# A change to a kernel

A Trainium2 kernel in raw Bass. Each change is traced through the code before it is run; then its result is given, and at the end why.

## The inputs

From the reference program:

~~~python
kernel_name = 'mk_gnn_preln_d2_gnn_r8_9c01ce'
~~~

The reference program's inputs, by name, type and shape:

~~~text
x: float32 [12500, 128]
src: int32 [212500]
dst: int32 [212500]
edge_attr_128: float32 [212500, 128]
edge_type_8: int32 [212500]
L0_gnn_W1: float32 [128, 128]
L0_gnn_b1: float32 [128]
L0_gnn_W2: float32 [128, 128]
L0_gnn_b2: float32 [128]
L1_gnn_basis1: float32 [4, 128, 128]
L1_gnn_comp1: float32 [8, 4]
L1_gnn_root1: float32 [128, 128]
L1_gnn_bias1: float32 [128]
L1_gnn_basis2: float32 [4, 128, 128]
L1_gnn_comp2: float32 [8, 4]
L1_gnn_root2: float32 [128, 128]
L1_gnn_bias2: float32 [128]
~~~

## The kernel

This version passes the check below. Parts that the changes do not touch are left out, as marked.

~~~python
from contextlib import ExitStack, contextmanager
import numpy as np
import concourse.bass as bass
from concourse import mybir
ALU = mybir.AluOpType
ACT = mybir.ActivationFunctionType
F32 = mybir.dt.float32
BF16 = mybir.dt.bfloat16
I32 = mybir.dt.int32
AX_X = mybir.AxisListType.X
P = 128
F = 128
# ... lines 13 to 67 left out
class Graph:
    def __init__(self, nc, ctx, N, E):
        self.N, self.E = N, E
        self.NBLK = -(-N // P)
        self.NBX = self.NBLK + 1
        self.NG = -(-(-(-E // GE)) // (2 * UNROLL)) * (2 * UNROLL)
        self.NT = self.NG * TG
        self.QP = self.NG // 4
        self.EQ = 4 * GE
        self.ELAST = E - (self.NG - 1) * GE
        self.NROWS = self.NBLK * P
        self.TRASH = self.NROWS
        assert 0 < self.ELAST <= GE and self.ELAST % TG == 0 and self.QP <= P
# ... lines 81 to 105 left out
        NBX, NT, NG = self.NBX, self.NT, self.NG
        self.xs = sb("xs", [P, NBX, F])
# ... lines 108 to 197 left out
def add_window(nc, dve, g, sums, window, s_pass, s_sum, entry, number, start=0):
# ... lines 199 to 201 left out
    for mask, at in ((g.mask_hi, b), (g.mask_lo, b + 1)):
        to = sums[:, bass.ds(at, 1), :].rearrange("p a r -> p (a r)")
        nc.vector.scalar_tensor_tensor(to, window, mask[:, bass.ds(entry, 1)], to, ALU.mult, ALU.add).then_inc(s_sum, 1)
# ... lines 205 to 215 left out
def prepare(nc, g, so, x, src, dst, edge_type, W1, b1, W2, b2, basis, comp, root, bias):
    N, E, NG, NBLK, NBX, QP, EQ = g.N, g.E, g.NG, g.NBLK, g.NBX, g.QP, g.EQ
    CB = 3
# ... lines 219 to 223 left out
    PART = NCH // 3
    WIDE = (QP - 1) // 32 * 32
    PIECES = 3 if WIDE else 2
    bounds = [0, PART * CB, 2 * PART * CB, NBX]
# ... lines 228 to 233 left out
    with ExitStack() as ctx:
# ... lines 235 to 238 left out
        wide = [sb(f"ids{k}", [P, EQ], I32) for k in range(3)]
        ids = [wide[k][0:QP, :] for k in range(3)]
        idf = [ids[k].bitcast(F32) for k in range(3)]
        spare = sb("spare", [P, max(EQ, g.NT)], I32)
        idt = spare[0:QP, 0:EQ]
        parts = sb("parts", [QP, 2, EQ], BF16)
        span = sb("span", [QP, 2, 4])
# ... lines 246 to 250 left out
        off_i = sb("off_i", [P, NG], I32)
        widest = sb("widest", [P, 1])
        fits = sb("fits", [P, 2])
        done_i = sb("done_i", [P, NG], I32)
        done_f = done_i[:, :].bitcast(F32)
        part_i = sb("part_i", [P, 1], I32)
        iota_i = sb("iota_i", [P, R], I32)
        pow2_i = sb("pow2_i", [P, 1], I32)
        dst_i = spare[:, 0:g.NT]
        scaled = sb("scaled", [F, F])
        digits = [wide[1][:, 0:EQ // 2].bitcast(BF16)[:, k * NTA:(k + 1) * NTA] for k in range(2)]
        pick = wide[1][:, EQ // 2:].bitcast(F32)
        one_hi = [wide[0][:, :].bitcast(BF16)[:, k * SLAB * DIG:(k + 1) * SLAB * DIG] for k in range(2)]
        one_lo = [spare[:, :].bitcast(BF16)[:, k * SLAB * LOW:(k + 1) * SLAB * LOW] for k in range(2)]
        bin_i = sb("bin_i", [P, P], I32)
        part_j = sb("part_j", [P, 2], I32)
        part_f = sb("part_f", [P, 2])
        bin_hi = sb("bin_hi", [P, P])
        bin_lo = sb("bin_lo", [P, P])
        agree = sb("agree", [P, DIG // 2 * LOW])
        agree_hi = sb("agree_hi", [P, P])
        before = sb("before", [P, P])
        upto = sb("upto", [P, P])
        by_bin = sb("by_bin", [P, DIG // 2 * LOW])
        sums8 = sb("sums8", [P, LOW])
        hist = sb("hist", [P, 1])
        end = sb("end", [P, 1])
        room = spare[:, SLAB * LOW:]
        ended = room[:, 0:NMAIN // 2].bitcast(BF16)
        fix_i = [room[:, NMAIN // 2 + k * P:NMAIN // 2 + k * P + NFIX] for k in range(2)]
        fix_f = room[:, NMAIN // 2 + 2 * P:NMAIN // 2 + 2 * P + NFIX].bitcast(F32)
        hist_b = room[:, NMAIN // 2 + 3 * P:NMAIN // 2 + 4 * P].bitcast(F32)
        assert SLAB * LOW + NMAIN // 2 + 4 * P <= EQ
        two_p = sb("two_p", [P, 1])
        neglog = sb("neglog", [P, P])
        b2b = sb("b2b", [P, F])
        bsum = sb("bsum", [P, F])
        bpart = [sb(f"bpart{k}", [P, F], BF16) for k in range(3)]
        basis_sb = [sb(f"basis_sb{k}", [F, NBASIS, F]) for k in range(2)]
        comp_sb = [sb(f"comp_sb{k}", [P, R * NBASIS]) for k in range(2)]
        bn = sb("bn", [P, NBX, 6])
        bn_tmp = sb("bn_tmp", [P, NBX])
        h = [sb(f"h{k}", [P, CB, F]) for k in range(NH)]
        rest = [sb(f"rest{k}", [P, CB, F]) for k in range(NR)]
        split = [sb(f"split{k}", [P, CB, 3, F], BF16) for k in range(NSP)]
        s_binned = sem("p_binned")
        s_counted = sem("p_counted")
        s_pads = sem("p_pads")
        s_x = [sem(f"p_x{k}") for k in range(3)]
        s_ids = [sem(f"p_ids{k}") for k in range(3)]
        s_idf = sem("p_idf")
        s_col_tr = sem("p_col_tr")
        s_col = sem("p_col")
        s_wrel = sem("p_wrel")
        s_weights = sem("p_weights")
        s_iota = sem("p_iota")
        s_chain = sem("p_chain")
        s_parts = sem("p_parts")
        s_rows = sem("p_rows")
        s_last = sem("p_last")
        s_span = sem("p_span")
        s_span_out = sem("p_span_out")
        s_span_in = sem("p_span_in")
        s_neglog = sem("p_neglog")
        s_bsum = sem("p_bsum")
        s_bn = sem("p_bn")
        s_norm = sem("p_norm")
        s_std = sem("p_std")
        s_h = sem("p_h")
        s_part1 = sem("p_part1")
        s_rest1 = sem("p_rest1")
        s_part2 = sem("p_part2")
        s_part3 = sem("p_part3")
        s_split_out = [sem(f"p_split_out{k}") for k in range(NSP)]
        x_rest = N - (NBLK - 1) * P
        x_main = x[0:(NBLK - 1) * P, :].rearrange("(b p) f -> p b f", p=P)
        ids_in = (dst, src, edge_type)
        block = ctx.enter_context(nc.Block())
        @block.sync
        def _(sp):
# ... lines 331 to 342 stand in the diff
                sp.dma_start(g.split_dram[c * CB * P:(c + 1) * CB * P, :].rearrange("(b p) f -> p b f", p=P),
                             split[k][:, :, :, :].rearrange("p b k f -> p b (k f)")).then_inc(s_split_out[k], 16)
            def store_rows():
                sp.wait_ge(s_parts, 1)
                for half in range(2):
                    for s in range(4):
                        sp.dma_start(g.rows_dram[:, half, :].rearrange("(q s) e -> q s e", s=4)[:, s, :],
                                     parts[:, half, s * GE:(s + 1) * GE]).then_inc(s_rows, 16)
            sp.wait_ge(s_ids[1], 16 * PIECES)
            sp.dma_start(g.last_dram.rearrange("(a e) -> a e", a=1), ids[1][QP - 1:QP, EQ - GE:EQ]).then_inc(s_last, 16)
            sp.wait_ge(s_span, 2)
            for k in range(2):
                sp.dma_start(g.span_dram[k, :].rearrange("(q s) -> q s", s=4), span[:, k, :]).then_inc(s_span_out, 16)
            sp.wait_ge(s_span_out, 32)
            sp.dma_start(span_b[:, :, :], g.span_dram.partition_broadcast(P)).then_inc(s_span_in, 16)
            for c in range(PART):
                store(c)
            store_rows()
            for c in range(PART, NCH):
                store(c)
            sp.wait_ge(s_rows, 8 * 16)
            for k in range(NSP):
                sp.wait_ge(s_split_out[k], 16 * len(range(k, NCH, NSP)))
        @block.gpsimd
        def _(pool):
            nc.gpsimd.memset(g.ident[:, :], 0.0).then_inc(s_iota, 1)
            pool.wait_ge(s_iota, 1)
            nc.gpsimd.affine_select(out=g.ident[:, :], in_=g.ident[:, :], compare_op=ALU.not_equal, fill=1.0,
                                    base=0, pattern=[[-1, P]], channel_multiplier=1).then_inc(s_iota, 1)
            nc.gpsimd.iota(part_i[:, :], [[0, 1]], base=0, channel_multiplier=1).then_inc(s_iota, 1)
            nc.gpsimd.iota(iota_i[:, :], [[1, R]], base=0, channel_multiplier=0).then_inc(s_iota, 1)
            nc.gpsimd.iota(first_i[:, :], [[P, NG]], base=0, channel_multiplier=0).then_inc(s_iota, 1)
            nc.gpsimd.iota(done_i[:, :], [[1, NG // 4], [0, 4]], base=1 - SETTLE // 4, channel_multiplier=0).then_inc(s_iota, 1)
            nc.gpsimd.iota(bin_i[:, :], [[1, P]], base=0, channel_multiplier=0).then_inc(s_iota, 1)
            nc.gpsimd.iota(so.unit_row[:, 0:NMAIN], [[UNIT, NMAIN]], base=0, channel_multiplier=0).then_inc(s_iota, 1)
            pool.wait_ge(s_weights, 16 * 12)
            chain = Chain(pool, s_wrel)
            for k in range(2):
                for r in range(R):
                    w = g.wrel[k][:, r * F:(r + 1) * F]
                    for b in range(NBASIS):
                        c = r * NBASIS + b
                        chain(nc.gpsimd.tensor_scalar(scaled[:, :] if b else w, basis_sb[k][:, b, :], comp_sb[k][:, c:c + 1], None, ALU.mult))
                        if b:
# ... lines 387 to 397 stand in the diff
            act.dma_start(g.b1c[:, :], b1.rearrange("(f a) -> f a", a=1)).then_inc(s_weights, 16)
            for k in range(2):
                act.dma_start(comp_sb[k][:, :], comp[k].rearrange("r b -> (r b)").partition_broadcast(P)).then_inc(s_weights, 16)
                act.dma_start(basis_sb[k][:, :, :], basis[k].rearrange("b i o -> i b o")).then_inc(s_weights, 16)
                act.dma_start(g.wroot[k][:, :], root[k]).then_inc(s_weights, 16)
                act.dma_start(g.biasb[k][:, :], bias[k].partition_broadcast(P)).then_inc(s_weights, 16)
            def columns(turn):
                col = (g.dstcol, g.srccol, g.etcol)[turn]
                for s in range(4):
                    act.wait_ge(s_col_tr, turn * 4 + s + 1)
                    nc.scalar.activation(col[:, :].rearrange("p (q s j) -> p s j q", s=4, j=TG)[:, s],
                                         g.bank[s][:, 0:TG * QP].rearrange("p (j q) -> p j q", j=TG), ACT.Copy).then_inc(s_col, 1)
            def deviation(k):
                rstd = g.rstd[:, bounds[k]:bounds[k + 1]]
                act.wait_ge(s_norm, 2 * k + 1)
                nc.scalar.activation(rstd, rstd, ACT.Sqrt, bias=g.eps[:, 0:1]).then_inc(s_std, 1)
            def second_part(c):
                act.wait_ge(s_rest1, c + 1)
                nc.scalar.activation(split[c % NSP][:, :, 1, :], rest[c % NR][:, :, :], ACT.Copy).then_inc(s_part2, 1)
            def split_chunk(c):
                need(act, s_rest1, c - NH + 1)
                for i in range(c * CB, c * CB + CB):
                    nc.scalar.activation(h[c % NH][:, i - c * CB, :], g.xs[:, i, :], ACT.Relu,
                                         bias=g.shift[:, i:i + 1], scale=g.rstd[:, i:i + 1]).then_inc(s_h, 1)
                act.wait_ge(s_h, c * CB + CB)
                need(act, s_split_out[c % NSP], c // NSP * 16)
                nc.scalar.activation(split[c % NSP][:, :, 0, :], h[c % NH][:, :, :], ACT.Copy).then_inc(s_part1, 1)
# ... lines 425 to 432 stand in the diff
                    split_chunk(c)
                    if c == 2 * PART + 3:
                        columns(2)
                    if k < 2 and c == bounds[k + 1] // CB - 3:
                        deviation(k + 1)
            for c in range(NCH - LAG, NCH):
                second_part(c)
        @block.tensor
        def _(pe):
            pe.wait_ge(s_iota, 8)
            def turn_ids(k):
                pe.wait_ge(s_idf, k + 1)
                for s in range(4):
                    need(pe, s_col, k * 4 + s - 3)
                    for j in range(TG):
                        ins = nc.tensor.transpose(g.bank[s][:, j * QP:(j + 1) * QP],
# ... lines 449 to 458 stand in the diff
                for c in range(0, count, 8):
                    ins = nc.tensor.matmul(joint, one_hi[n % 2][:, c * DIG:(c + 8) * DIG], one_lo[n % 2][:, c * LOW:(c + 8) * LOW],
                                           start=n == 0 and c == 0, stop=n == len(slabs) - 1 and c == count - 8)
                ins.then_inc(s_counted, 1)
            turn_ids(2)
            pe.wait_ge(s_binned, len(slabs) + 1)
            for b in range(LOW):
                ins = nc.tensor.matmul(totals, pick[:, b * P:(b + 1) * P], sums8[:, b:b + 1], start=b == 0, stop=b == LOW - 1)
            ins.then_inc(s_counted, 1)
            pe.wait_ge(s_binned, len(slabs) + 2)
            nc.tensor.matmul(g.bank[6][:, 0:P], hist_b, before[:, :], start=True, stop=True)
            nc.tensor.matmul(ends, upto[:, :], hist[:, :], start=True, stop=True).then_inc(s_counted, 1)
            pe.wait_ge(s_binned, len(slabs) + 3)
            nc.tensor.matmul(g.bank[7][:, 0:NMAIN], g.ones3[:, :], ended, start=True, stop=True).then_inc(s_counted, 1)
        @block.vector
        def _(dve):
            chain = Chain(dve, s_chain)
            v = nc.vector
            v.memset(g.xs[:, NBLK - 1:NBX, :], 0.0).then_inc(s_pads, 1)
            v.memset(ids[0][WIDE:QP, :], PAD_DST).then_inc(s_pads, 1)
            v.memset(ids[1][WIDE:QP, :], g.TRASH).then_inc(s_pads, 1)
            v.memset(ids[2][WIDE:QP, :], R).then_inc(s_pads, 1)
            chain(v.memset(so.zeros[:, :], 0.0))
            chain(v.memset(neglog[:, :], -LOG2))
            chain(v.memset(g.eps[:, :], EPS))
            def to_floats(k):
                if k == 0:
                    dve.wait_ge(s_parts, 1)
                if k == 1:
                    dve.wait_ge(s_last, 16)
                dve.wait_ge(s_ids[k], 16 * PIECES)
                v.tensor_copy(idf[k], ids[k]).then_inc(s_idf, 1)
            def group_spans():
                by_group = [ap.rearrange("q (s e) -> q s e", s=4) for ap in (idf[0], idt.bitcast(F32))]
                dve.wait_ge(s_idf, 1)
                v.tensor_reduce(span[:, 0, :], by_group[0], AX_X, ALU.min).then_inc(s_span, 1)
                chain(v.scalar_tensor_tensor(by_group[1], by_group[0], float(PAD_DST), by_group[0], ALU.is_lt, ALU.mult))
                v.tensor_reduce(span[:, 1, :], by_group[1], AX_X, ALU.max).then_inc(s_span, 1)
            def dst_parts():
                dve.wait_ge(s_ids[0], 16 * PIECES)
                chain(v.tensor_scalar(idt, ids[0], 7, None, ALU.arith_shift_right))
                chain(v.tensor_copy(parts[:, 0, :], idt))
                chain(v.tensor_scalar(idt, ids[0], P - 1, None, ALU.bitwise_and))
                v.tensor_copy(parts[:, 1, :], idt).then_inc(s_parts, 1)
            def moments(k):
                dve.wait_ge(s_x[k], 32 if k == 2 else 16)
                for b in range(bounds[k], bounds[k + 1]):
                    v.bn_stats(bn[:, b, :], g.xs[:, b, :]).then_inc(s_bn, 1)
            def variance(k):
                dve.wait_ge(s_bn, bounds[k + 1])
                norm_stats(nc, chain, g, bn, bn_tmp, slice(bounds[k], bounds[k + 1]))
                v.engine_nop().then_inc(s_norm, 1)
            def scales(k):
                dve.wait_ge(s_std, k + 1)
                norm_scale(nc, chain, g, slice(bounds[k], bounds[k + 1]))
                v.engine_nop().then_inc(s_norm, 1)
            def third_part(c):
                dve.wait_ge(s_part2, c + 1)
                v.tensor_tensor(split[c % NSP][:, :, 2, :], rest[c % NR][:, :, :], split[c % NSP][:, :, 1, :],
                                ALU.subtract).then_inc(s_part3, 1)
            def split_chunks(c0, c1):
                for c in range(c0, c1):
                    need(dve, s_part3, c - NR + 1)
                    dve.wait_ge(s_part1, c + 1)
                    v.tensor_tensor(rest[c % NR][:, :, :], h[c % NH][:, :, :], split[c % NSP][:, :, 0, :],
                                    ALU.subtract).then_inc(s_rest1, 1)
                    if c >= LAG:
                        third_part(c - LAG)
            def constants():
                dve.wait_ge(s_iota, 8)
                chain(v.tensor_copy(g.part[:, :], part_i[:, :]))
                chain(v.tensor_copy(g.iota_c[:, :, :], bin_i[:, :].unsqueeze(2).to_broadcast([P, P, TG])))
                chain(v.tensor_copy(g.iota_r[:, :], iota_i[:, :]))
                chain(v.tensor_copy(first, first_i[:, :]))
                chain(v.tensor_scalar(g.trash_row[:, :], g.part[:, :], float(g.TRASH + 1), None, ALU.add))
            def low_bits():
                dve.wait_ge(s_col, 4)
                chain(v.tensor_copy(dst_i, g.dstcol[:, :]))
                chain(v.tensor_scalar(dst_i, dst_i, P - 1, None, ALU.bitwise_and))
                chain(v.tensor_copy(g.local16[:, :], dst_i))
# ... lines 539 to 570 left out
            def same_partition():
                blk = so.src_blk[:, :].rearrange("p (g j) -> p g j", j=TG)
                to = so.within[:, :].rearrange("p (g j) -> p g j", j=TG)
                chain(v.memset(to[:, :, 0], 0.0))
                for j in range(1, TG):
                    chain(v.tensor_tensor(to[:, :, j], blk[:, :, j], blk[:, :, 0], ALU.is_equal))
                    for k in range(1, j):
                        chain(v.tensor_tensor(off_f[:, 0:g.NA], blk[:, :, j], blk[:, :, k], ALU.is_equal))
                        chain(v.tensor_tensor(to[:, :, j], to[:, :, j], off_f[:, 0:g.NA], ALU.add))
            def count_slabs(n0, n1):
                for n in range(n0, min(n1, len(slabs))):
                    c0, count = slabs[n]
                    need(dve, s_counted, n - 1)
                    for to, size, digit in ((one_hi[n % 2], DIG, digits[0]), (one_lo[n % 2], LOW, digits[1])):
                        ins = v.tensor_tensor(to[:, 0:count * size].rearrange("p (c d) -> p c d", d=size),
                                              g.iota_c[:, 0:size, 0].unsqueeze(1).to_broadcast([P, count, size]),
                                              digit[:, c0:c0 + count].unsqueeze(2).to_broadcast([P, count, size]), ALU.is_equal)
                    ins.then_inc(s_binned, 1)
            def bin_sums():
                dve.wait_ge(s_counted, len(slabs))
                chain(v.tensor_tensor(by_bin[:, :], g.bank[5][:, 0:DIG // 2 * LOW], agree[:, :], ALU.mult))
                chain(v.tensor_reduce(sums8[:, :], by_bin[:, :].rearrange("p (i b) -> p b i", b=LOW), AX_X, ALU.add))
            def histogram():
                dve.wait_ge(s_counted, len(slabs) + 1)
                chain(v.tensor_copy(hist[:, :], g.bank[5][:, 64:65]))
                v.tensor_copy(hist_b, hist[:, :].to_broadcast([P, P])).then_inc(s_binned, 1)
            def unit_ends():
                dve.wait_ge(s_counted, len(slabs) + 2)
                chain(v.tensor_copy(end[:, :], g.bank[5][:, 65:66]))
                v.tensor_scalar(ended, so.unit_row[:, 0:NMAIN], end[:, 0:1], None, ALU.is_ge).then_inc(s_binned, 1)
            def fix_units():
                row, up = fix_i[0], fix_i[1]
                to_row, to_blk, to_off = so.unit_row[:, NMAIN:], so.unit_blk[:, NMAIN:], so.unit_off[:, NMAIN:]
                chain(v.tensor_copy(row, g.bank[6][:, 0:NFIX]))
                chain(v.tensor_scalar(up, row, UNIT - 1, None, ALU.add))
                chain(v.tensor_scalar(up, up, -UNIT, None, ALU.bitwise_and))
                chain(v.tensor_scalar(row, row, -2, None, ALU.bitwise_and))
                chain(v.tensor_scalar(to_row, row, g.NA * GE - UNIT, None, ALU.min))
                chain(v.tensor_tensor(up, up, to_row, ALU.subtract))
                chain(v.tensor_copy(fix_f, up))
                chain(v.tensor_scalar(fix_f, fix_f, two_p[:, 0:1], None, ALU.is_gt))
                chain(v.tensor_scalar(to_off, so.iota_f[:, 0:NFIX], -float(P), BIG, ALU.mult, ALU.add))
                chain(v.tensor_tensor(to_off, to_off, fix_f, ALU.mult))
                chain(v.tensor_scalar(to_off, to_off, -BIG, None, ALU.add))
                chain(v.tensor_scalar(to_blk, bin_i[:, 0:NFIX], NBX - 1, None, ALU.min))
            def main_units():
                dve.wait_ge(s_counted, len(slabs) + 3)
                chain(v.tensor_copy(so.unit_blk[:, 0:NMAIN], g.bank[7][:, 0:NMAIN]))
                chain(v.tensor_scalar(so.unit_off[:, 0:NMAIN], g.bank[7][:, 0:NMAIN], -float(P), None, ALU.mult))
            def duplicates():
                chain(v.tensor_scalar(pow2_i[:, :], g.part[:, :], -float(1 << 23), 190.0 * (1 << 23), ALU.mult, ALU.add))
                chain(v.tensor_copy(g.pow2[:, :].bitcast(I32), pow2_i[:, :]))
                chain(v.tensor_scalar(g.dup_above[:, :], pow2_i[:, :].bitcast(F32), 2.5, None, ALU.mult))
                v.memset(g.cnt[:, :, :], 0.0)
                v.memset(g.zero16[:, :], 0.0)
                v.memset(g.ones3[:, :], 1.0)
                chain(v.memset(g.bias3[:, :], 0.0))
                chain(v.memset(g.coef[0:2, :], 1.0))
                chain(v.memset(g.coef[0:1, :], float(P)))
            def group_bases():
                dve.wait_ge(s_span_in, 16)
                chain(v.tensor_tensor(off_f[:, :], span_b[:, 1, :], span_b[:, 0, :], ALU.subtract))
                chain(v.reduce_max(widest[:, :], off_f[:, :], AX_X))
                chain(v.tensor_scalar(fits[:, 0:1], widest[:, :], float(P), None, ALU.is_lt))
                chain(v.tensor_tensor(g.base_f[:, :], span_b[:, 0, :], first, ALU.subtract))
                chain(v.scalar_tensor_tensor(g.base_f[:, :], g.base_f[:, :], fits[:, 0:1], first, ALU.mult, ALU.add))
                chain(v.tensor_copy(g.base[:, :], g.base_f[:, :]))
            def group_blocks():
                chain(v.tensor_scalar(g.blk[:, :], g.base[:, :], 7, None, ALU.arith_shift_right))
                chain(v.tensor_scalar(off_i[:, :], g.base[:, :], P - 1, None, ALU.bitwise_and))
                chain(v.tensor_copy(blk_f[:, :], g.blk[:, :]))
                chain(v.tensor_copy(off_f[:, :], off_i[:, :]))
                chain(v.tensor_copy(done_f, done_i[:, :]))
                chain(v.tensor_tensor(done_f, done_f, blk_f[:, :], ALU.subtract))
                chain(v.reduce_max(widest[:, :], done_f, AX_X))
            def group_masks():
                chain(v.tensor_scalar(fits[:, 1:2], widest[:, :], 0.0, fits[:, 0:1], ALU.is_le, ALU.mult))
                chain(v.tensor_scalar(g.mask_hi[:, :], off_f[:, :], g.part[:, 0:1], None, ALU.is_le))
                chain(v.tensor_scalar(g.mask_lo[:, :], g.mask_hi[:, :], -1.0, 1.0, ALU.mult, ALU.add))
                chain(v.tensor_scalar(g.neg_nid[:, :], g.base_f[:, :], g.part[:, 0:1], -1.0, ALU.add, ALU.mult))
                chain(v.tensor_scalar(blk_f[:, :], blk_f[:, :], float(P), g.part[:, 0:1], ALU.mult, ALU.add))
                chain(v.scalar_tensor_tensor(g.nid_res[:, :], g.mask_lo[:, :], float(P), blk_f[:, :], ALU.mult, ALU.add))
                chain(v.tensor_copy(g.ctl[:, :], fits[:, :]))
            def wanted():
                chain(v.tensor_scalar(off_f[:, :], g.neg_nid[:, :], -1.0, None, ALU.mult))
                chain(v.tensor_copy(off_i[:, :], off_f[:, :]))
                chain(v.tensor_scalar(off_i[:, :], off_i[:, :], P - 1, None, ALU.bitwise_and))
                chain(v.tensor_copy(g.want[:, :], off_i[:, :]))
            def biases():
                dve.wait_ge(s_bsum, 1)
                chain(v.tensor_tensor(bsum[:, :], g.bank[4][:, 0:F], b2b[:, :], ALU.add))
                for k in range(3):
                    chain(v.tensor_copy(bpart[k][:, :], bsum[:, :]))
                    chain(v.tensor_tensor(bsum[:, :], bsum[:, :], bpart[k][:, :], ALU.subtract))
                    for j in range(TG):
                        chain(v.tensor_copy(g.bias3[32 * k:32 * k + 1, j * F:(j + 1) * F], bpart[k][32 * k:32 * k + 1, :]))
# ... lines 667 to 675 stand in the diff
            chain(v.tensor_scalar(g.neg_b1[:, :], g.b1c[:, :], -1.0, None, ALU.mult))
            split_chunks(0, 2)
            moments(1)
            split_chunks(2, 3)
            variance(1)
            split_chunks(3, 4)
            constants()
            split_chunks(4, 5)
            low_bits()
            split_chunks(5, 6)
            source_blocks()
            split_chunks(6, 8)
            count_slabs(0, 2)
            split_chunks(8, 9)
            bin_constants()
            split_chunks(9, PART)
            scales(1)
            split_chunks(PART, PART + 1)
            count_slabs(2, 4)
            split_chunks(PART + 1, PART + 2)
            moments(2)
            split_chunks(PART + 2, PART + 3)
            variance(2)
            bin_masks()
            split_chunks(PART + 3, PART + 4)
            count_slabs(4, 6)
            split_chunks(PART + 4, PART + 5)
            count_slabs(6, len(slabs))
            split_chunks(PART + 5, PART + 6)
            to_floats(2)
            bin_sums()
            split_chunks(PART + 6, PART + 7)
            bin_picks()
            split_chunks(PART + 7, PART + 8)
            duplicates()
            split_chunks(PART + 8, PART + 9)
            group_bases()
            split_chunks(PART + 9, 2 * PART)
            scales(2)
            split_chunks(2 * PART, 2 * PART + 1)
            histogram()
            split_chunks(2 * PART + 1, 2 * PART + 2)
            group_blocks()
            unit_ends()
            split_chunks(2 * PART + 2, 2 * PART + 4)
            group_masks()
            split_chunks(2 * PART + 4, 2 * PART + 5)
            fix_units()
            split_chunks(2 * PART + 5, 2 * PART + 6)
            wanted()
            main_units()
            split_chunks(2 * PART + 6, 2 * PART + 7)
            same_partition()
            split_chunks(2 * PART + 7, 2 * PART + 9)
            biases()
            split_chunks(2 * PART + 9, NCH)
            for c in range(NCH - LAG, NCH):
                third_part(c)
def filter_layer(nc, g, so, edge_attr, src):
    N, E, NG, NA, NBX = g.N, g.E, g.NG, g.NA, g.NBX
    NE = 4
    NTO = 4
    NU = 4
    HALF = TG // 2
    with ExitStack() as ctx:
        def sb(name, shape, dt=F32):
            return ctx.enter_context(nc.sbuf_tensor(name, shape, dt))
        def sem(name):
            return nc.alloc_semaphore(name)
        edges = [sb(f"edges{k}", [P, TG, F]) for k in range(NE)]
        rows = [sb(f"rows{k}", [2, GE], BF16) for k in range(NE)]
        low = [sb(f"low{k}", [P, GE], BF16) for k in range(NE)]
        src_row = [sb(f"src_row{k}", [P, GE], I32) for k in range(2)]
        unit = [sb(f"unit{k}", [P, UNITS, UNIT // P, F + 1]) for k in range(NU)]
        unit_hot = [sb(f"unit_hot{k}", [P, UNITS, UNIT // P, P]) for k in range(2)]
        place = sb("place", [P, TG])
        win = [sb(f"win{k}", [P, 3 * F], BF16) for k in range(NE)]
        edges_t = [sb(f"edges_t{k}", [F, GE]) for k in range(2)]
        log1p = [sb(f"log1p{k}", [F, GE]) for k in range(2)]
        soft = [sb(f"soft{k}", [F, GE]) for k in range(2)]
# ... lines 756 to 810 left out
        def _(sp):
            def load_edges(s, k):
                need(sp, s_tr, s.at(NE - 1))
                if isinstance(s.i, int) and s.c == NG - 1 and g.ELAST < GE:
                    sp.dma_start(edges[k][0:g.ELAST // TG, :, :],
                                 edge_attr[(NG - 1) * GE:E, :].rearrange("(p j) f -> p j f", j=TG)).then_inc(s_edges[k], 16)
# ... lines 817 to 1059 left out
        def _(dve):
# ... lines 1061 to 1085 left out
            def message(s, to, lag, bank):
                v.tensor_tensor(to[:, :, 0:F], bank[:, :].rearrange("p (j f) -> p j f", j=TG),
# ... lines 1088 to 1120 left out
            def add_unit(b, m):
# ... lines 1122 to 1125 left out
                to = g.xs[:, bass.ds(at, 1), :].rearrange("p a f -> p (a f)")
                need(dve, s_added, b.at(lag) * UNITS + m)
                v.tensor_tensor(to, to, reduced[m], ALU.add).then_inc(s_added, 1)
# ... lines 1129 to 1240 left out
def make_table(nc, g, hacc):
    NBLK = g.NBLK
    HL = 2
    ML = HL + 2
    with ExitStack() as ctx:
# ... lines 1246 to 1270 left out
        s_x = sem("t_x")
# ... lines 1272 to 1289 left out
        def _(act):
            def step(s):
                if s.live(HL, NBLK):
# ... lines 1293 to 1295 left out
                    nc.scalar.activation(h[k][:, :], one(g.xs, s.at(HL)), ACT.Relu, bias=shift[k][:, 0:1],
# ... lines 1297 to 1330 left out
        def _(dve):
# ... lines 1332 to 1337 left out
            def step(s):
# ... lines 1339 to 1346 left out
                if s.live(0, NBLK):
                    need(dve, s_added, s.at(0) + 1)
                    v.tensor_tensor(one(g.xs, s.at(0)), one(g.xs, s.at(0)), added[k0][:, :], ALU.add).then_inc(s_x, 1)
# ... lines 1350 to 1352 left out
                if s.live(0, NBLK):
                    need(dve, s_x, s.at(0) + 1)
                    apart(dve, g.gate)
                    v.bn_stats(bn[k0][:, :], one(g.xs, s.at(0))).then_inc(s_bn, 1)
# ... lines 1357 to 1389 left out
def convolve(nc, g, hacc, which, out):
    NG = g.NG
    sums = hacc if which == 0 else g.xs
# ... lines 1393 to 1397 left out
    NBLK = g.NBLK
    TAIL = max(AHEAD + 4, OUT0 + 4 * (NBLK - 1) + 1 - NG) if weigh else AHEAD + 4
    HALF = R * F // 2
    with ExitStack() as ctx:
# ... lines 1402 to 1496 left out
        else:
            @block.sync
            def _(sp):
                rest = g.N - (NBLK - 1) * P
                def settled():
                    def store(t):
                        need(sp, s_sum, settled_sums(t))
                        sp.dma_start(out[bass.ds(t * P, P), :], one(g.xs, t)).then_inc(s_out, 16)
# ... lines 1505 to 1509 left out
                def finish():
# ... lines 1511 to 1516 left out
                    with sp.Fori(0, NBLK - 1) as t:
                        sp.dma_start(out[bass.ds(t * P, P), :], one(g.xs, t)).then_inc(s_out, 16)
                for_order(sp, g, settled, None, finish)
                need(sp, s_sum, 2 * NG)
                sp.dma_start(out[(NBLK - 1) * P:g.N, :], g.xs[0:rest, NBLK - 1, :]).then_inc(s_out, 16)
# ... lines 1522 to 1645 left out
        def _(dve):
# ... lines 1647 to 1662 left out
            def copy_left(t, k, used):
# ... lines 1664 to 1669 left out
                v.tensor_tensor(one(g.xs, t), one(g.xs, t), own_part[:, :], ALU.add).then_inc(s_nodes, 1)
# ... lines 1671 to 1762 left out
~~~

## The check

Each version is built for the chip and then run in the instruction-level simulator with its race detector on. The run must end, and the outputs must be finite and agree with the reference within bounds. A version can fail by a data race, a semaphore race, a deadlock, NaN or inf, wrong values, a read of memory that it has not written, or a refusal by the build. The simulator fills memory that was never written with NaN and refuses most reads of bytes that still belong to an earlier tile.

## Change 1, to the kernel above

~~~diff
--- before.py
+++ after.py
@@ -331,12 +331,11 @@
             if WIDE:
                 for k, ap in enumerate(ids_in):
                     sp.dma_start(ids[k][0:WIDE, :], ap[0:WIDE * EQ].rearrange("(q e) -> q e", e=EQ)).then_inc(s_ids[k], 16)
-            for k, ap in enumerate(ids_in):
-                sp.wait_ge(s_pads, k + 2)
-                sp.dma_start(ids[k][WIDE:QP - 1, :],
-                             ap[WIDE * EQ:(QP - 1) * EQ].rearrange("(q e) -> q e", e=EQ)).then_inc(s_ids[k], 16)
-                sp.dma_start(ids[k][QP - 1:QP, 0:E - (QP - 1) * EQ],
-                             ap[(QP - 1) * EQ:E].rearrange("(a e) -> a e", a=1)).then_inc(s_ids[k], 16)
+            for k in range(3):
+                to = min(bounds[k + 1], NBLK - 1)
+                sp.dma_start(g.xs[:, bounds[k]:to, :], x_main[:, bounds[k]:to, :]).then_inc(s_x[k], 16)
+            sp.wait_ge(s_pads, 1)
+            sp.dma_start(g.xs[0:x_rest, NBLK - 1, :], x[(NBLK - 1) * P:N, :]).then_inc(s_x[2], 16)
             def store(c):
                 k = c % NSP
                 sp.wait_ge(s_part3, c + 1)
@@ -387,11 +386,12 @@
                             chain(nc.gpsimd.tensor_tensor(w, w, scaled[:, :], ALU.add))
         @block.scalar
         def _(act):
-            for k in range(3):
-                to = min(bounds[k + 1], NBLK - 1)
-                act.dma_start(g.xs[:, bounds[k]:to, :], x_main[:, bounds[k]:to, :]).then_inc(s_x[k], 16)
-            act.wait_ge(s_pads, 1)
-            act.dma_start(g.xs[0:x_rest, NBLK - 1, :], x[(NBLK - 1) * P:N, :]).then_inc(s_x[2], 16)
+            for k, ap in enumerate(ids_in):
+                act.wait_ge(s_pads, k + 2)
+                act.dma_start(ids[k][WIDE:QP - 1, :],
+                             ap[WIDE * EQ:(QP - 1) * EQ].rearrange("(q e) -> q e", e=EQ)).then_inc(s_ids[k], 16)
+                act.dma_start(ids[k][QP - 1:QP, 0:E - (QP - 1) * EQ],
+                             ap[(QP - 1) * EQ:E].rearrange("(a e) -> a e", a=1)).then_inc(s_ids[k], 16)
             act.dma_start(g.w2[:, :], W2).then_inc(s_weights, 16)
             act.dma_start(b2b[:, :], b2.partition_broadcast(P)).then_inc(s_weights, 16)
             act.dma_start(g.w1[:, :], W1).then_inc(s_weights, 16)
@@ -425,8 +425,8 @@
                 if c >= LAG:
                     second_part(c - LAG)
             columns(0)
+            columns(1)
             deviation(0)
-            columns(1)
             for k in range(3):
                 act.wait_ge(s_norm, 2 * k + 2)
                 for c in range(bounds[k] // CB, bounds[k + 1] // CB):
@@ -449,10 +449,10 @@
                                                   idf[k][:, s * GE + j:(s + 1) * GE:TG], g.ident[0:QP, 0:QP])
                     ins.then_inc(s_col_tr, 1)
             turn_ids(0)
+            turn_ids(1)
             pe.wait_ge(s_neglog, 1)
             pe.wait_ge(s_weights, 16 * 12)
             nc.tensor.matmul(g.bank[4][:, 0:F], neglog[:, :], g.w2[:, :], start=True, stop=True).then_inc(s_bsum, 1)
-            turn_ids(1)
             joint, totals, ends = g.bank[5][:, 0:DIG // 2 * LOW], g.bank[5][:, 64:65], g.bank[5][:, 65:66]
             for n, (c0, count) in enumerate(slabs):
                 pe.wait_ge(s_binned, n + 1)
@@ -667,9 +667,9 @@
             dst_parts()
             to_floats(0)
             to_floats(1)
+            group_spans()
             moments(0)
             variance(0)
-            group_spans()
             scales(0)
             dve.wait_ge(s_weights, 16 * 12)
             v.tensor_scalar(neglog[:, :], neglog[:, :], g.b1c[:, 0:1], None, ALU.add).then_inc(s_neglog, 1)
~~~

### Trace

1. The diff, in order.
 - SP: the narrow id pieces (`s_ids`, waits on `s_pads` 2..4) go out; the x loads into `g.xs` (`s_x`, wait on `s_pads` 1) come in.
 - ACT: the reverse exchange, ahead of the weight loads.
 - ACT: `columns(1)` moves before `deviation(0)` (`s_col_tr`, `s_col`, `s_norm`, `s_std`).
 - PE: `turn_ids(1)` moves before the bank 4 matmul (`s_idf`, `s_neglog`, `s_weights`, `s_bsum`).
 - DVE: `group_spans()` moves before `moments(0)` (`idf[0]`, `idt`, `span`, `s_span`).

2. Id pieces: can a load land before its pad memset? DVE increments `s_pads` to 1 for the `xs` tail, then 2, 3, 4 for ids 0, 1, 2. ACT waits `k + 2`: 2, 3, 4. Each DMA thus follows its own memset. The wide piece writes rows `0:WIDE`, disjoint from `WIDE:QP`. The two narrow pieces cover rows `WIDE:QP-1` and row `QP-1`, also disjoint.

3. `s_ids[k]` now takes increments from two queues. With `WIDE` nonzero, one piece comes from SP and two from ACT, 48 in all; otherwise 32. Could a wait be met by a partial mix? Every printed wait is `16 * PIECES`, the whole total. The Trainium skill's DMA page warns that completion is not FIFO and partial counts say nothing; a full total needs neither order nor identity.

4. `last_dram` on SP reads `ids[1][QP-1:QP, EQ-GE:EQ]`, which may hold pad bytes. SP no longer waits on `s_pads` 3 itself. The path is now memset, `s_pads` 3, ACT's wait, ACT's DMAs, `s_ids[1]` full, SP's wait. The memset is ordered through that chain. The in-place `to_floats(1)` still waits `s_last` 16, so the integer read is over before overwriting.

5. The x loads: k = 0 and 1 add 16 each; k = 2 adds 16 plus 16 from the rest load. `moments` waits 16, 16, 32. The main loads stop at `NBLK - 1`, so they miss the memset blocks; the rest load waits `s_pads` 1. ACT reads `g.xs` in `split_chunk` only after `s_norm`, which DVE raises after its `s_x` wait. `bounds`, `x_main`, `x_rest` are defined before the block. Orders hold.

6. Is there a circular wait at the start? SP needs only `s_pads` 1 before waiting on `s_ids[1]`. ACT issues ids on `s_pads` 2..4 from DVE's first four memsets, which wait on nothing. DVE then runs `dst_parts`, `to_floats(0)`, and `to_floats(1)` on `s_last`, fed by SP. Nothing in this path needs x, weights or PE.

7. PE and ACT: `turn_ids(0)` needs `s_idf` 1, with negative or zero `s_col` needs. `turn_ids(1)` needs `s_idf` 2 and `s_col` 1, 2, 3, 4 for s = 0..3. `columns(0)` supplies those as each bank is copied out, so the PE write to bank s follows ACT's read of it. `columns(1)` waits `s_col_tr` 5..8, supplied without `s_neglog`. Then `deviation(0)` waits `s_norm` 1 from DVE's `variance(0)`, which depends on nothing in ACT. DVE's `scales(0)` waits `s_std` 1, then raises `s_neglog`; PE reaches the bank 4 matmul after `turn_ids(1)`. No cycle. Leaving `turn_ids(1)` behind the weights was never a data need: it reads `idf[1]` and `g.ident`, covered by `s_idf` and `s_iota` 8.

8. Bank 4 result: `biases` waits `s_bsum` 1 directly, so it does not lean on the old PE order. The matmul reads `neglog` and `g.w2`, still guarded by both waits. Weight increments: 4 plus 2 × 4 = 12, matching `16 * 12`.

9. DVE: `group_spans` reads `idf[0]` after `s_idf` 1, the first of three increments from one engine. It overwrites `idt`, whose last reader raised `s_parts`; `to_floats(0)` waited for that. The max reduce follows the chained write. SP waits `s_span` 2 for both spans. `moments(0)` touches `bn` and `xs`, not `spare`. `low_bits` overwrites `spare` much later, after intervening waited DVE work.

10. Does `scales(0)` lose an ordering formerly given by `group_spans`? Its `s_std` wait follows ACT's sqrt, which follows `s_norm` from `variance(0)`. The bodies of `norm_stats` and `norm_scale` are left out, as is `source_blocks`, which precedes use of `digits` over `wide[1]`; PE now reads `idf[1]` no later in its queue than before.

11. No operand, engine legality or size changes: the DMAs are plain copies on SP and ACT, both HWDGE. The riskiest access is the SP read of the padded `ids[1]` row, closed by the full `sp.wait_ge(s_ids[1], 16 * PIECES)`. The forecast is a pass, the residue being the unprinted helpers.

Verdict before the run: it passes the check (chance of passing: 94 in 100).

### Result

The version passed the check. It also gave the right result on a Trainium2 chip.

## Why change 1 passed

A near version deadlocked:

~~~text
DeadlockException: Deadlock detected!
simulate(): machine quiescent with 22 timeline(s) still parked — deadlock:
  core 0 I-1023: parked on SemWait { wait: SyncWait { sync_type: semaphore, id: 136, ant_name: Some("p_std"), wait_mode: sem_ge_imm, wait_value: Some(1), wait_reg: None }, receive_overhead_ns: 7 }
  core 0 I-1587: parked on SemWait { wait: SyncWait { sync_type: semaphore, id: 96, ant_name: Some("barrier_Pool_Activation_PE_DVE_SP_gather"), wait_mode: sem_ge_imm, wait_value: Some(4), wait_reg: None }, receive_overhead_ns: 8 }
[cut]
~~~

From that version to this one:

~~~diff
--- before.py
+++ after.py
@@ -450,8 +450,8 @@
                     ins.then_inc(s_col_tr, 1)
             turn_ids(0)
+            turn_ids(1)
             pe.wait_ge(s_neglog, 1)
             pe.wait_ge(s_weights, 16 * 12)
             nc.tensor.matmul(g.bank[4][:, 0:F], neglog[:, :], g.w2[:, :], start=True, stop=True).then_inc(s_bsum, 1)
-            turn_ids(1)
             joint, totals, ends = g.bank[5][:, 0:DIG // 2 * LOW], g.bank[5][:, 64:65], g.bank[5][:, 65:66]
             for n, (c0, count) in enumerate(slabs):
~~~

The place most easily broken is the start-up order between ACT, PE and DVE. ACT now runs `columns(1)` before `deviation(0)`. It waits for `s_col_tr` 5 to 8, which only `turn_ids(1)` on PE supplies. DVE stops in `scales(0)` at `dve.wait_ge(s_std, k + 1)` until `deviation(0)` has run, and raises `s_neglog` only afterwards.

In the near version PE stood at `pe.wait_ge(s_neglog, 1)` with `turn_ids(1)` still behind it. PE waited for DVE, DVE for ACT, and ACT for PE. The message fits: I-1023 is parked on `p_std` with value 1, the wait of `scales(0)`. The other two waits of the cycle fall in the cut part, so they are likely, read from the code.

Here `turn_ids(1)` stands ahead of `pe.wait_ge(s_neglog, 1)`. It needs `s_idf` 2, raised by `to_floats(1)` before `scales(0)`, and `s_col` 1 to 4 from `columns(0)`. Both come without `s_std`, so the circle is open. The `s_col` needs also keep each bank's new transposes behind ACT's copy of the old ones. The deciding rule comes from the code: each engine meets its waits in program order. The run confirms it.

The trace in hindsight. The forecast was right. Step 7 decided it: it took `columns(1)` as "supplied without `s_neglog`" and found no cycle, which is exactly the point where the near version stopped. One clause of step 7 is false: `variance(0)` "depends on nothing in ACT". DVE first passes `dve.wait_ge(s_ids[0], 16 * PIECES)` and the same wait for `s_ids[1]`, and two pieces of each now come from ACT. Those DMAs are issued before `columns(0)`, so no cycle follows. Step 10 left a doubt about the unprinted `norm_stats`, `norm_scale` and `source_blocks`; the passing run and the right result on the chip settle it for this version.

To carry over. When a helper that waits on another engine moves ahead of a step on its own engine, check that the matching producer block does not sit behind a wait which that delayed step must release, following the circle through every engine in it.
